# A change to a kernel

A Trainium2 kernel in raw Bass. Each change is traced through the code before it is run; then its result is given, and at the end why.

## The inputs

From the reference program:

~~~python
kernel_name = 'mk_decoder_postln_d1_seqx_r4_7f9eba'
~~~

The reference program's inputs, by name, type and shape:

~~~text
x: float32 [32, 112, 256]
ctx_1024: float32 [32, 375, 256]
mask_BxSxS2_ff0: float32 [32, 112, 375]
L0_attn_norm1_w: float32 [256]
L0_attn_in_proj_w: float32 [1064, 256]
L0_attn_conv_w: float32 [544, 1, 4]
L0_attn_conv_b: float32 [544]
L0_attn_A_param: float32 [8, 16]
L0_attn_dt_bias: float32 [8]
L0_attn_D_skip: float32 [8]
L0_attn_out_proj_w: float32 [256, 512]
L0_attn_out_proj_b: float32 [256]
L0_attn_norm2_w: float32 [256]
L0_attn_fc1_w: float32 [1024, 256]
L0_attn_fc1_b: float32 [1024]
L0_attn_fc2_w: float32 [256, 1024]
L0_attn_fc2_b: float32 [256]
L0_xattn_ln_g: float32 [256]
L0_xattn_ln_b: float32 [256]
L0_xattn_cln_g: float32 [256]
L0_xattn_cln_b: float32 [256]
L0_xattn_Wq: float32 [256, 1024]
L0_xattn_Wkv: float32 [256, 128]
L0_xattn_Wout: float32 [1024, 256]
L0_xattn_W1: float32 [256, 2048]
L0_xattn_W2: float32 [1024, 256]
L0_ffn_w1: float32 [1024, 256]
L0_ffn_b1: float32 [1024]
L0_ffn_w2: float32 [256, 1024]
L0_ffn_b2: float32 [256]
~~~

## The kernel

This version passes the check below. Parts that the changes do not touch are left out, as marked.

~~~python
from contextlib import ExitStack
import numpy as np
import concourse.bass as bass
from concourse import mybir
FP32 = mybir.dt.float32
INT32 = mybir.dt.int32
FP16 = mybir.dt.float16
FP8 = mybir.dt.float8e4
ALU = mybir.AluOpType
ACT = mybir.ActivationFunctionType
B, S, D = 32, 112, 256
J = 375
GB = 4
NG = B // GB
T = GB * S
KD = D // 128
# ... lines 17 to 25 left out
KH = HID // 128
HA, DH = 16, 64
KA = HA * DH // 128
JT, JP = 3, 125
MAGIC = float(0x5F3759DF)
RMS_EPS, LN_EPS, BC_EPS = 1e-6, 1e-5, 1e-6
XR = 3
LOG1P = [float(c) for c in np.polynomial.chebyshev.Chebyshev.interpolate(
    lambda w: np.log1p(w) / w, 10, domain=[1e-9, 1]).convert(kind=np.polynomial.Polynomial).coef]
class Count:
    def __init__(self, sem, per, first=0, apart=None):
        self.sem, self.per, self.first, self.apart = sem, per, first, apart
    def value(self, i, k):
        return i * self.per + (k + self.first)
def hold(eng, count, i, k=0, apart=None):
    v = count.value(i, k)
    if isinstance(v, int) and v <= 0:
        return
    eng.wait_ge(count.sem, v)
    if apart is not None:
        eng.sem_inc(apart, 1)
RSQRT = 10
# ... lines 48 to 58 left out
LN = 3 * GB + 1 + RSQRT
# ... lines 60 to 65 left out
        self.nc, self.at = nc, at
# ... lines 67 to 71 left out
def mixer(nc, ctx0, PS, ident, i_in, x_dram, xm_dram, bc_roots, w):
# ... lines 73 to 106 left out
    X = sb("m_X", [S, XR, GB, D])
    bo = sb("bo", [S, D])
    bf2 = sb("bf2", [S, D])
    xs = sb("m_xs", [S, GB, D])
# ... lines 111 to 114 left out
    st = sb("m_st", [S, 80])
    rr = sb("m_rr", [S, 20])
    bn = sb("m_bn", [S, GB, 6])
    mv = sb("m_mv", [S, GB, 2])
# ... lines 119 to 122 left out
    def count(name, per):
        return Count(ctx0.enter_context(nc.semaphore(name)), per)
# ... lines 125 to 193 left out
    def token(i, b):
        return X[:, i % XR, b, :]
    def sync(sp, early_loads):
        def tokens_in(i):
            sp.dma_start(X[:, i % XR, :, :], x_dram[i * GB:(i + 1) * GB, :, :].rearrange("b s d -> s b d")).then_inc(x_in[i % XR].sem, 16)
# ... lines 199 to 201 left out
        def spread_roots(i):
            sp.wait_ge(a_rr.sem, a_rr.value(i, a_rr.per))
# ... lines 204 to 235 left out
    def tensor(pe, column_means):
        def turn_tokens(i):
            pe.wait_ge(a_nv.sem, a_nv.value(i, a_nv.per))
# ... lines 239 to 243 left out
            for k in range(KD):
                for b in range(GB):
                    last = pe.transpose(bank(tokens_at(i) + k)[:, b * S:(b + 1) * S], xs[:, b, k * 128:(k + 1) * 128], ident[0:S, 0:S])
# ... lines 247 to 268 left out
        def squared_sums(i):
            hold(pe, b_yt, i - 1, b_yt.per)
# ... lines 271 to 280 left out
        def turn_u(i):
            pe.wait_ge(a_si.sem, a_si.value(i, a_si.per))
# ... lines 283 to 288 left out
        def scan(i):
            pe.wait_ge(a_uTc.sem, a_uTc.value(i, GB))
            pe.wait_ge(a_Lm.sem, a_Lm.value(i, a_Lm.per))
            pe.wait_ge(a_R.sem, a_R.value(i, a_R.per))
# ... lines 293 to 332 left out
        def turn_mixed(i):
            pe.wait_ge(b_nv.sem, b_nv.value(i, b_nv.per))
            for k in range(KD):
                for b in range(GB):
                    last = pe.transpose(bank(turned_at(i) + k)[:, b * S:(b + 1) * S], xs[:, b, k * 128:(k + 1) * 128], ident[0:S, 0:S])
# ... lines 338 to 351 left out
        def down(i, b0=0, b1=GB):
            if b0 == 0:
                pe.wait_ge(b_yt.sem, b_yt.value(min(i + 1, LAST), b_yt.per))
# ... lines 355 to 416 left out
    def scalar(act):
# ... lines 418 to 422 left out
        def squares_a(i):
# ... lines 424 to 426 left out
            square_sums(i, lambda b: token(i, b), a_sq, st[:, 0:4])
        def scaled_a(i):
            if i == 0:
                act.wait_ge(a_r0.sem, a_r0.per)
            else:
                act.wait_ge(a_rr.sem, a_rr.value(i - 1, a_rr.per))
            hold(act, a_xt, i - 1, 1)
            hold(act, b_xt, i - 2, 1)
            for b in range(GB):
                act.activation(xs[:, b, :], token(i, b), ACT.Copy, scale=rr[:, b:b + 1]).then_inc(a_nv.sem, 1)
# ... lines 437 to 441 left out
        def squares_b(i):
            act.wait_ge(b_x1.sem, b_x1.value(i, 4))
            hold(act, a_sq, min(i + 2, NG - 1), GB)
            square_sums(i, lambda b: x1[:, i % XR, b, :], b_sq, st[:, 4:8])
# ... lines 446 to 451 left out
        def step_relu(i):
            hold(act, a_Lm, i - 1, a_Lm.per)
# ... lines 454 to 462 left out
        def bc_parts(i):
# ... lines 464 to 466 left out
            hold(act, a_si, i - 1, a_si.per)
            tanh_half(i, 0, BCa[:, 0, :], a_cv, 3)
            tanh_half(i, 1, BCa[:, 1, :], a_cv, 6)
            hold(act, a_R, i - 1, a_R.per)
# ... lines 471 to 487 left out
        def heads(i, part):
            if part == 0:
                act.wait_ge(a_L.sem, a_L.value(i, 2))
                hold(act, b_mt, i - 1, b_mt.per)
            for n in range(2 * part, 2 * part + 2):
                c, h = divmod(n, HG)
# ... lines 494 to 535 left out
        act.dma_start(X[:, 0, :, :], x_dram[0:GB, :, :].rearrange("b s d -> s b d")).then_inc(x_in[0].sem, 16)
# ... lines 537 to 565 left out
    def vector(dve, mean_weights, centred):
        def roots(i):
            sums, v, y, t = st[:, 0:8], st[:, 8:28], rr[:, :], st[:, 28:48]
# ... lines 569 to 574 left out
            dve.tensor_scalar(v[:, 16:20], mv[:, :, 1], LN_EPS, None, ALU.add).then_inc(a_rr.sem, 1)
# ... lines 576 to 578 left out
        def roots_last():
            v, y, t = st[:, 8:12], rr[:, GB:2 * GB], st[:, 28:32]
            dve.wait_ge(b_sq.sem, b_sq.value(NG - 1, GB))
            dve.tensor_scalar(v, st[:, 4:8], 1.0 / D, RMS_EPS, ALU.mult, ALU.add).then_inc(b_lr.sem, 1)
            dve.wait_ge(b_lr.sem, 1)
            rsqrt(dve, v, y, t, b_lr, 0, 1)
        def roots_result(i, k):
            v, y, t = st[:, 8:12], rr[:, 16:20], st[:, 28:32]
            dve.wait_ge(b_ln.sem, b_ln.value(i, 2 * GB))
            dve.tensor_scalar(v, mv[:, :, 1], LN_EPS, None, ALU.add).then_inc(b_lr.sem, 1)
            dve.wait_ge(b_lr.sem, b_lr.value(k, 1))
            rsqrt(dve, v, y, t, b_lr, k, 1)
        def roots_first():
            v, y, t = st[:, 8:12], rr[:, 0:4], st[:, 28:32]
            dve.wait_ge(a_sq.sem, a_sq.value(0, GB))
            dve.tensor_scalar(v, st[:, 0:4], 1.0 / D, RMS_EPS, ALU.mult, ALU.add).then_inc(a_r0.sem, 1)
            dve.wait_ge(a_r0.sem, 1)
            rsqrt(dve, v, y, t, a_r0, 0, 1)
        def scaled_b(i):
            hold(dve, a_xt, min(i + 1, NG - 1), 1)
            for b in range(GB):
                dve.tensor_scalar(xs[:, b, :], x1[:, i % XR, b, :], rr[:, GB + b:GB + b + 1], None, ALU.mult).then_inc(b_nv.sem, 1)
# ... lines 601 to 625 left out
        def softplus(i):
            dve.wait_ge(a_abs.sem, a_abs.value(i, 2))
            hold(dve, a_ch, i - 1, a_ch.per)
# ... lines 629 to 652 left out
        def scale_bc(i):
# ... lines 654 to 657 left out
            dve.wait_ge(a_dt.sem, a_dt.value(i, a_dt.per))
# ... lines 659 to 662 left out
        def left(i):
            dve.wait_ge(a_ch.sem, a_ch.value(i, a_ch.per))
            dve.wait_ge(a_dB.sem, a_dB.value(i, 3))
            hold(dve, a_Lm, i - 1, a_Lm.per)
# ... lines 667 to 694 left out
        def mixed_b(i):
            hold(dve, x_out[i % XR], i // XR)
            for c in range(2):
                dve.wait_ge(b_op.sem, b_op.value(i, 2 * c + 2))
                dst = x1[:, i % XR, 2 * c:2 * c + 2, :]
                dve.tensor_tensor(dst, bank(6 + c)[0:S, :].rearrange("p (b d) -> p b d", d=D), X[:, i % XR, 2 * c:2 * c + 2, :], ALU.add).then_inc(b_x1.sem, 1)
                dve.wait_ge(b_x1.sem, b_x1.value(i, 2 * c + 1))
                dve.tensor_tensor(dst, dst, bo[:, :].unsqueeze(1).to_broadcast([S, 2, D]), ALU.add).then_inc(b_x1.sem, 1)
        def result_b(i):
# ... lines 704 to 711 left out
            norm_stats(dve, i, lambda b: x1[:, i % XR, b, :], bn, mv, b_ln, GB, ready=ready)
        def normed_result(i):
            for b in range(GB):
                dst = x1[:, i % XR, b, :]
                dve.tensor_scalar(dst, dst, mv[:, b, 0:1], rr[:, 16 + b:17 + b], ALU.subtract, ALU.mult).then_inc(b_out.sem, 1)
# ... lines 717 to 736 left out
        dve.memset(st[:, 4:8], 1.0).then_inc(s_one.sem, 1)
        dve.memset(mv[:, :, :], 1.0).then_inc(s_one.sem, 1)
# ... lines 739 to 782 left out
        def result_mean():
            for b in range(GB):
                dve.wait_ge(b_ln.sem, b_ln.value(LAST, b + 1))
                dve.bn_aggr(mv[:, b, :], bn[:, b, :]).then_inc(b_ln.sem, 1)
        return scaled_last, results, roots_result, normed_result, result_half, result_mean
    def gpsimd(pool):
        def chain(i):
            F, G = Fb[:, :, :], Gb[:, :, :]
            pool.wait_ge(a_dt.sem, a_dt.value(i, a_dt.per))
# ... lines 792 to 816 left out
        def right(i):
            F = Fb[:, :, :].rearrange("p c (b j l) -> p c b j l", b=GB, l=Q)
            G = Gb[:, :, :].rearrange("p c (b j l) -> p c b j l", b=GB, l=Q)
            pool.wait_ge(a_ch.sem, a_ch.value(i, a_ch.per))
# ... lines 821 to 834 left out
            hold(pool, b_mt, i - 1, b_mt.per)
# ... lines 836 to 854 left out
        def residuals_b(i):
            pool.wait_ge(b_nv.sem, b_nv.value(i, b_nv.per))
            for c in range(2):
                dst = x1[:, i % XR, 2 * c:2 * c + 2, :]
                pool.tensor_tensor(dst, dst, X[:, i % XR, 2 * c:2 * c + 2, :], ALU.add).then_inc(b_r.sem, 1)
# ... lines 860 to 865 left out
        pool.memset(gm[:, 1], 0.0).then_inc(s_zero.sem, 1)
        pool.wait_ge(s_zero.sem, 4)
        pool.wait_ge(s_acol.sem, 2)
        chain(0)
        right(0)
        for i in range(NG):
            if i + 1 < NG:
                chain(i + 1)
                right(i + 1)
            if i + 1 == NG:
                pool.wait_ge(s_w2.sem, 5 * 16)
            residuals_b(i)
    return sync, tensor, scalar, vector, gpsimd
ROWS = 128
NP = HA // 2 * S // ROWS
STEPS = GB * NP
U = 2 * STEPS
SLOT = 4
MISC = (6, 7, 4, 5)
# ... lines 885 to 891 stand in the diff
JW = JC * BLK
AHEAD_BY = 2
RING = NP + AHEAD_BY
V_AT, V_TAKEN = (1, 2), 3
V_BANKS = (2, 3, 4, 5)
UP_BANKS = (0, 2, 3, 4)
# ... lines 898 to 904 stand in the diff
def schedule():
    at = {(p, s): [] for p in range(STEPS) for s in "XY"}
    at[0, "X"] += [("query", 4), ("query", 5)]
    at[1, "X"] += [("query", 6)]
    at[2, "X"] += [("query", 7)]
    at[6, "X"] += [("gate", 0)]
    at[6, "Y"] += [("value", 0)]
    at[7, "X"] += [("gate", 1)]
    at[7, "Y"] += [("value", 1)]
    at[10, "X"] += [("gate", 2)]
    at[11, "X"] += [("value", 2)]
    at[13, "X"] += [("gate", 4)]
    at[13, "Y"] += [("back", 0), ("back", 1), ("value", 3)]
    at[14, "X"] += [("value", 4)]
    at[14, "Y"] += [("gate", 5)]
    at[15, "X"] += [("value", 5)]
    at[16, "X"] += [("gate", 6)]
    at[17, "X"] += [("value", 6)]
    at[17, "Y"] += [("gate", 7)]
    at[18, "X"] += [("value", 7)]
    at[19, "X"] += [("ftoken", 0), ("ftoken", 1)]
# ... lines 926 to 930 left out
    at[25, "X"] += [("token", 0), ("token", 1)]
    at[25, "Y"] += [("down", 0)]
    at[26, "X"] += [("query", 0)]
    at[26, "Y"] += [("down", 1)]
    at[27, "X"] += [("query", 1), ("query", 2)]
    at[27, "Y"] += [("query", 3)]
    for b in range(GB):
        at[(b - 1) % GB * NP + NP - 2, "Y" if b == 3 else "X"].insert(0, ("kv", b))
    return at
def schedule_first(at):
    first = {place: [piece for piece in at[place] if piece[0] not in ("gate", "value")] for place in at}
# ... lines 942 to 952 left out
START = [("token", 0), ("token", 1), ("mlp", 0), ("mlp", 1), ("query", 0), ("mlp", 2), ("query", 1), ("mlp", 3), ("query", 2),
# ... lines 954 to 959 left out
SEAT = {"gate": (3, 3) + (1,) * 6, "value": (2, 2, 2) + (0,) * 5, "out": (1, 0), "kv": (2, 2, 2, 1), "query": (1, 0, 1, 2, 3, 2, 0, 0),
        "back": (2, 3), "ftoken": (2, 3), "token": (2, 3), "down": (0, 0), "up": (0, 1) * 4}
# ... lines 962 to 965 left out
def ordered(it):
    at = AT_FIRST if it == 0 else AT
    return [(p, piece) for p in range(STEPS) for s in "XY" for piece in at[p, s]
            if not (it == 0 and piece in BEHIND) and not (it == NG - 1 and piece in AHEAD)]
WHERE = {it: {piece: p for p, piece in ordered(it)} for it in range(NG)}
def last_on(it, k, before):
# ... lines 972 to 974 left out
    return last_on(it - 1, k, STEPS) if it > 0 else None
class Seats:
    def __init__(self):
        body, opening = ([x for p in range(STEPS) for s in "XY" for x in at[p, s] if x[0] != "out" or x[2] == KA - 1] for at in (AT, AT_FIRST))
        self.start, _ = self.places(STARTED, True)
        self.first, n0 = self.places([("start",) + x for x in STARTED] + [x for x in opening if x not in BEHIND])
        self.body, self.per = self.places(body)
        self.last, _ = self.places([x for x in body if x not in AHEAD])
        self.base = [n0[k] - self.per[k] for k in range(SEATS)]
    def places(self, order, start=False):
        n, at = [0] * SEATS, {}
# ... lines 986 to 990 left out
    def before(self, it, piece):
# ... lines 992 to 996 left out
        if it == NG - 1:
            return k, self.base[k] + (NG - 1) * self.per[k] + self.last[piece]
        return k, it * self.per[k] + (self.base[k] + self.body[piece])
def norm_stats(dve, i, src, bn, mv, done, width, k0=0, ready=lambda b: None):
    for b in range(width):
        ready(b)
        dve.bn_stats(bn[:, b, :], src(b)).then_inc(done.sem, 1)
    for b in range(width):
        dve.wait_ge(done.sem, done.value(i, k0 + b + 1))
        dve.bn_aggr(mv[:, b, :], bn[:, b, :]).then_inc(done.sem, 1)
def norm_root(dve, i, mv, st, done, width, k0=0):
    v, y, t = st[:, 0:width], st[:, width:2 * width], st[:, 2 * width:3 * width]
    dve.wait_ge(done.sem, done.value(i, k0 + 2 * width))
    dve.tensor_scalar(v, mv[:, 0:width, 1], LN_EPS, None, ALU.add).then_inc(done.sem, 1)
    dve.wait_ge(done.sem, done.value(i, k0 + 2 * width + 1))
    rsqrt(dve, v, y, t, done, i, k0 + 2 * width + 1)
def norm_apply(dve, src, dst, mv, st, done, width):
    y = st[:, width:2 * width]
    for b in range(width):
        dve.tensor_scalar(dst(b), src(b), mv[:, b, 0:1], y[:, b:b + 1], ALU.subtract, ALU.mult).then_inc(done.sem, 1)
def attention(nc, ctx0, PS, apart, ident, xm_dram, ctx_dram, ctx_turned, roots_dram, mask_dram, out_dram, w):
    sb = Arena(nc, ARENA_AT)
    cx = sb("x_cx", [JP, JT, D])
    cols = sb("x_cols", [128, 8])
    fb1 = sb("f_b1", [128, KH])
    st = sb("x_st", [128, 64])
    bn = sb("x_bn", [128, 4 * GB, 6])
    mv = sb("x_mv", [128, 4 * GB, 2])
# ... lines 1025 to 1027 left out
    X = sb("X", [S, XB, GB, D])
# ... lines 1029 to 1032 left out
    xs = sb("x_xs", [S, GB, D])
# ... lines 1034 to 1036 left out
    cT = sb("x_cT", [128, KD, J])
    rb = sb("x_rb", [128, J])
# ... lines 1039 to 1053 left out
    so = sb("x_so", [S, GB, D])
    OT.append(sb("x_OT1", [128, GB, KA * S]))
    wo = sb("x_wo", [128, KA, D])
    w2 = sb("x_w2", [128, KH, D])
    fw1 = sb("f_w1", [128, KD, HID])
    assert sb.at <= ARENA_END
    def count(name, per, first=0):
        return Count(ctx0.enter_context(nc.semaphore(name)), per, first, apart)
    ln_g, ln_b, cg, cb = (cols[:, 2 * n:2 * n + 2] for n in range(4))
    fw2 = ff[:, :, 0:D]
    oq = th[0:S, :, :].rearrange("p k t -> p (k t)").bitcast(FP16)[:, 0:GB * D].rearrange("p (b d) -> p b d", d=D)
    l_q = count("x_lq", 0)
    l_kv = count("x_lkv", 0)
    l_x = [count(f"x_lx{n}", 16) for n in range(XB)]
    l_w1 = count("x_lw1", 0)
    l_w2 = count("x_lw2", 0)
    l_up = count("f_lup", 0)
    l_down = count("f_ldown", 0)
    s_half = count("x_half", 0)
    s_q = count("f_q", 0)
    l_cx = count("x_lcx", 16 * GB)
    l_ct = count("x_lct", 16 * GB)
    l_va = [count(f"x_lva{n}", VPARTS * 16 * GB // 2) for n in range(2)]
    c_t = count("c_t", GB)
    l_rs = count("x_lrs", 16 * GB)
    l_rb = count("x_lrb", 16 * GB)
    w_col = count("w_col", 0)
    w_mean = count("w_mean", 0)
    w_done = count("w_done", 0)
    l_mk = [count(f"x_lmk{n}", 16 * STEPS // SLOT) for n in range(SLOT)]
# ... lines 1084 to 1092 stand in the diff
    h_e = count("h_e", U)
    h_r = count("h_r", STEPS)
    h_n = count("h_n", U)
    h_t = count("h_t", U)
    h_o = count("h_o", GB)
# ... lines 1098 to 1106 stand in the diff
    t_bk = count("t_bk", 1)
    t_so = count("t_so", 1)
    t_ln = count("t_ln", HLN)
    t_ft = count("t_ft", 1)
    t_fx = count("t_fx", 1)
    t_up = count("t_up", KH)
    t_hq = count("t_hq", KH)
    t_dn = count("t_dn", 1)
    t_s = count("t_s", 1)
    t_fl = count("t_fl", HLN)
    t_out = count("t_out", 16)
    def bank(n):
        return PS[:, n, :]
    def token(ap, i, b):
        return ap[:, i % XB, b, :]
    def vacant(eng, it, piece):
        k, n = seats.before(it, piece)
        if n > 0:
            eng.wait_ge(free[k].sem, n)
        if k >= 2:
            b, r = divmod(WHERE[it][piece], NP)
# ... lines 1128 to 1130 left out
    def filled(eng, it, piece):
        k, n = seats.before(it, piece)
        eng.wait_ge(full[k].sem, n + 1)
        return bank(MISC[k]), free[k].sem
# ... lines 1135 to 1137 left out
    def back(i, p, n):
        return (i, p - n) if p >= n else (i - 1, p - n + STEPS)
    def tile_of(p):
        b, n = divmod(p, NP)
        return (n + NP - AHEAD_BY * (b % 2)) % NP
    def place_of(p):
        return tile_of(p) + AHEAD_BY * (p // NP % 2)
# ... lines 1145 to 1152 left out
    def held_by(it, b):
        return it + 1 if b == 0 else it
# ... lines 1155 to 1171 left out
        for k in range(KD):
            dve.scalar_tensor_tensor(out=wkv[:, k, :], in0=wkv[:, k, :], scalar=cg[:, k:k + 1], in1=bank(4)[:, 0:2 * DH],
                                     op0=ALU.mult, op1=ALU.subtract).then_inc(w_done.sem, 1)
        dve.tensor_copy(kvb[:, :], bank(4)[:, 2 * DH:2 * DH + 1]).then_inc(w_done.sem, 1)
    def sync(sp, mlp):
        def masks(i, p):
            b, r = p // NP, tile_of(p)
            hold(sp, h_m, i, 2 * (p - SLOT) + 2)
            src = mask_dram[i * GB + b, Q * r:Q * r + ROWS, :]
            sp.dma_start(mk[:, p % SLOT, :], src).then_inc(l_mk[p % SLOT].sem, 16)
        def contexts(i, b):
            sp.dma_start(cx[:, :, :], ctx_dram[i * GB + b, :, :].rearrange("(p t) d -> p t d", p=JP)).then_inc(l_cx.sem, 16)
        def turned_in(i, b):
            sp.dma_start(cT[:, :, :], ctx_turned[i * GB + b, :, :].rearrange("(k p) j -> p k j", p=128)).then_inc(l_ct.sem, 16)
        def values(i, b):
            sp.wait_ge(c_t.sem, c_t.value(i, b + 1))
            hold(sp, h_o, i, b - 1)
            for a in range(RB):
                for k in range(DH // BLK):
# ... lines 1191 to 1200 stand in the diff
        def group(it, first=False, last=False):
            for p in range(STEPS):
                if p == 15 and not first and not last:
                    sp.wait_ge(o_s.sem, o_s.value(it, 0))
                    tokens_in(it + 1)
                if p == 6 and it >= 2:
                    result(it - 2)
                if p + 3 < STEPS:
                    masks(it, p + 3)
                elif not last:
                    masks(it + 1, p + 3 - STEPS)
                if first and p == 3:
                    tokens_out(LAST - 1)
                if first and p == MLP_NORM + 2:
                    tokens_out(LAST)
                if first and p == MLP_NORM + 4:
                    for i in range(NG - XR, NG):
                        stored(i)
                    for dst, src in ((w2[:, :, :], w["x_w2"]), (wo[:, :, :], w["x_wo"])):
                        sp.dma_start(dst, src).then_inc(l_w2.sem, 16)
                    for dst, src in ((fw1[:, :, :], w["f_w1"]), (fb1[:, :], w["f_b1"])):
                        sp.dma_start(dst, src).then_inc(l_up.sem, 16)
                b, r = divmod(p, NP)
                if last and b == GB - 1:
                    continue
                n, g = (b + 1) % GB, it + (b + 1) // GB
                if r == 1:
                    filled(sp, made_in(it, b), ("kv", b))
                    turned_in(g, n)
                if r == 2:
                    roots_out(g, n)
                    if g + (n + 1) // GB < NG:
                        contexts(g + (n + 1) // GB, (n + 1) % GB)
                if r == 3:
                    roots_in(g, n)
                if r == NP - 1:
                    values(g, n)
# ... lines 1238 to 1244 stand in the diff
        tokens_in(0)
        contexts(0, 0)
        scanned()
        sp.dma_start(wq[:, :, :], w["x_wq"]).then_inc(l_q.sem, 16)
        turned_in(0, 0)
        for p in range(3):
            masks(0, p)
        for dst, src in ((fw2[:, :, :], w["f_w2"]), (fb2[:, :], w["f_b2"])):
            sp.dma_start(dst, src).then_inc(l_down.sem, 16)
        stored(1)
        tokens_in(1)
        mixed()
        sp.dma_start(w1[:, :, :], w["x_w1"]).then_inc(l_w1.sem, 16)
        roots_out(0, 0)
        contexts(0, 1)
        roots_in(0, 0)
        tokens_out(LAST - 2)
        values(0, 0)
        group(0, first=True)
        for it in range(1, NG - 1):
            group(it)
        group(NG - 1, last=True)
        for h in range(2):
            b0 = (NG - 1) * GB + GH * h
            sp.wait_ge(t_fl.sem, t_fl.value(h, HLN))
            sp.dma_start(out_dram[b0:b0 + GH, :, :].rearrange("b s d -> s b d"), xs[:, pair_of(h), :]).then_inc(t_out.sem, 16)
# ... lines 1271 to 1278 stand in the diff
            for n in range(2) if p == 0 else (p + 1,) if p < NP else ():
                emptied(pe, i - 1 if n < QUERIES or i == 0 else i, ("query", n))
            if p % NP == 0:
                emptied(pe, made_in(i, b), ("kv", b))
            hold(pe, h_m, i, 2 * p)
            for e in range(2):
                rows = slice(DH * e, DH * e + DH)
                pe.matmul(bank(e)[:, 0:J], qT[rows, b, r * ROWS:(r + 1) * ROWS], kT[rows, b % 2, :], start=True, stop=True).then_inc(h_s.sem, 1)
        def times_v(i, b, part):
            if part == 0:
                it, p = (i, (b + 1) * NP + V_AT[0]) if b < GB - 1 else (i + 1, V_AT[0])
                for k in (2, 3) if it < NG else ():
                    user = last_on(it, k, p)
                    if user is not None:
                        emptied(pe, *user)
                pe.wait_ge(l_va[b % 2].sem, l_va[b % 2].value(i, VPARTS * 16 * (b // 2 + 1)))
                pe.wait_ge(h_t.sem, h_t.value(i, 2 * NP * (b + 1)))
                hold(pe, o_c, i, RB * b)
            places = slice(AHEAD_BY * (b % 2), AHEAD_BY * (b % 2) + NP)
            for c in range(JC // len(V_AT) * part, JC // len(V_AT) * (part + 1)):
                for a in range(RB):
                    rows = slice(BLK * a, BLK * a + BLK)
                    for e in range(2):
                        last = pe.matmul(bank(V_BANKS[a])[DH * e:DH * e + DH, 0:NP * BLK], va[rows, b % 2, c, :], blocks[rows, places, e, c, :],
# ... lines 1303 to 1305 left out
        def out_part(it, c, n):
# ... lines 1307 to 1312 left out
            for m in range(2 * n, 2 * n + 2):
                k, at = m % KA, slice(c * 128, (c + 1) * 128)
                lhs, rhs = (w2[:, k, at], ff[:, k, :]) if m < KH else (wo[:, k, at], OT[(it - 1) % 2][:, :, k * S:(k + 1) * S])
# ... lines 1316 to 1325 left out
        def tokens(it, piece, src):
            to, done = vacant(pe, it, piece)
            k = piece[-1]
            for b in range(GB):
                last = pe.transpose(to[:, b * S:(b + 1) * S], src[:, b, k * 128:(k + 1) * 128], ident[0:S, 0:S])
            last.then_inc(done, 1)
        def part(it, piece):
            kind, n = piece[0], piece[-1]
            if kind == "out":
                out_part(it, piece[1], n)
            elif kind == "back":
                if n == 0:
                    for c in range(KD):
                        emptied(pe, it, ("out", c, KA - 1))
                to, done = vacant(pe, it, piece)
                for b in (2 * n, 2 * n + 1):
                    for c in range(KD):
                        at = (b % 2) * D + c * 128
                        last = pe.transpose(to[0:S, at:at + 128], oT[:, c, b * S:(b + 1) * S], ident[:, :])
# ... lines 1345 to 1351 stand in the diff
                    for k in range(KD):
                        emptied(pe, it, ("token", k))
                up_tile(it, piece, wq, n * 128, xn)
            elif kind == "gate":
                up_tile(it, piece, w1, HID + n * 128, xn)
            elif kind == "value":
# ... lines 1358 to 1364 stand in the diff
                    for k in range(KD):
                        emptied(pe, it, ("ftoken", k))
                up_tile(it, piece, fw1, n * 128, fxn)
            elif kind == "down":
                if n == 0:
                    for m in (KH - 2, KH - 1):
                        emptied(pe, it, ("up", m))
                to, done = vacant(pe, it, piece)
                for b in range(2):
                    at = (2 * n + b) * S
                    for k in range(KH):
# ... lines 1376 to 1382 stand in the diff
                last.then_inc(done, 1)
        def group(it, first=False, last=False):
            for p in range(STEPS):
                scores(it, p)
                if first and p == MLP_SUM[1] + 1:
                    result_taken(LAST)
                parts(it, p, "X", first, last)
                if p % NP in V_AT and (p >= NP or not first):
                    i, at = back(it, p, NP)
                    times_v(i, at // NP, V_AT.index(p % NP))
                parts(it, p, "Y", first, last)
                if first and p in MLP_DOWN:
                    if p == MLP_DOWN[0]:
                        result_taken(LAST - 1)
                    down_token(MLP_DOWN.index(p))
                if last and p >= STEPS - 3:
                    early(p)
        def end_out(h, c, k0, k1):
            if h == 0 and c == 0 and k0 == 0:
# ... lines 1402 to 1410 left out
            for m in range(k0, k1):
                k, at = m % KA, slice(c * 128, (c + 1) * 128)
                lhs, rhs = (w2[:, k, at], half(ff[:, k, :], h)) if m < KH else (wo[:, k, at], OT[(NG - 1) % 2][:, pair_of(h), k * S:(k + 1) * S])
# ... lines 1414 to 1427 left out
        def end_turn(h):
            to = bank(6)
            pe.wait_ge(t_ln.sem, t_ln.value(h, HLN))
            for k in range(KD):
                for b in range(GH):
                    at = k * TH + b * S
                    last = pe.transpose(to[:, at:at + S], xs[:, GH * h + b, k * 128:(k + 1) * 128], ident[0:S, 0:S])
# ... lines 1435 to 1455 left out
        def early(p):
            if p == STEPS - 3:
                end_out(0, 0, 0, KH + KA)
            elif p == STEPS - 2:
# ... lines 1460 to 1463 left out
        def parts(it, p, slot, first, last):
            if first and p == W1_AT and slot == "X":
# ... lines 1466 to 1477 left out
        group(0, first=True)
        pe.wait_ge(l_w2.sem, 2 * 16)
        pe.wait_ge(s_half.sem, 1)
        pe.wait_ge(l_up.sem, 2 * 16)
        pe.wait_ge(s_q.sem, 2)
        for it in range(1, NG - 1):
# ... lines 1484 to 1499 left out
    def scalar(act, mlp):
# ... lines 1501 to 1510 left out
        def heads_out(i, b):
            if b == 0 and i >= 2:
                filled(act, i - 1, ("out", KD - 1, KA - 1))
            act.wait_ge(h_o.sem, h_o.value(i, b + 1))
            for a in range(RB):
                act.activation(OT[i % 2][:, b, :].rearrange("p (r a x) -> p r a x", a=RB, x=BLK)[:, :, a, :],
                               bank(V_BANKS[a])[:, 0:NP * BLK].rearrange("p (r x) -> p r x", x=BLK), ACT.Copy).then_inc(o_c.sem, 1)
        def part(it, piece):
            kind, n = piece[0], piece[-1]
            if kind == "token":
                src, done = filled(act, it, piece)
# ... lines 1522 to 1524 left out
            elif kind == "query":
                src, done = filled(act, it, piece)
# ... lines 1527 to 1529 left out
            elif kind == "gate":
                src, _ = filled(act, it, piece)
                if n == 0:
                    hold(act, f_s, it - 1, 0)
# ... lines 1534 to 1536 left out
            elif kind == "ftoken":
                src, done = filled(act, it, piece)
                act.activation(fxn[:, n, :], src[:, 0:T], ACT.Copy).then_inc(done, 1)
            elif kind == "up":
                src, done = filled(act, it, piece)
                if n == 0 and it > 1:
                    filled(act, it - 1, ("down", 1))
                act.activation(hq[:, n, :], src[:, 0:T], ACT.Relu, bias=fb1[:, n:n + 1], saturate=False).then_inc(done, 1)
            elif kind == "kv":
                src, done = filled(act, it, piece)
                hold(act, h_s, held_by(it, n), 2 * NP * (n - 1))
                act.activation(kT[0:DH, n % 2, :], src[0:DH, 0:J], ACT.Identity, bias=kvb[0:DH, :])
                act.wait_ge(c_v.sem, c_v.value(held_by(it, n), n + 1))
                act.activation(kT[DH:2 * DH, n % 2, :], src[0:DH, 0:J], ACT.Identity, bias=kvb[0:DH, :]).then_inc(done, 1)
            elif kind == "out" and n == KA - 1:
                src, done = filled(act, it, piece)
                if piece[1] == 0 and it > 1:
                    filled(act, it - 1, ("back", 1))
# ... lines 1555 to 1559 left out
        def group(it, first=False, last=False):
            for p in range(STEPS):
# ... lines 1562 to 1564 left out
                if p % NP == V_TAKEN and (p >= NP or not first):
                    i, at = back(it, p, NP)
                    heads_out(i, at // NP)
                parts(it, p, "X", first, last)
                parts(it, p, "Y", first, last)
                if last and p >= STEPS - 2:
                    end_out(0, p - (STEPS - 2))
        def end_out(h, c):
            if h == 0 and c == 0:
                filled(act, NG - 1, ("back", 1))
# ... lines 1575 to 1579 left out
        def end_up(h, n0, n1):
            for n in range(n0, n1):
                if h == 0 and n == 0:
                    filled(act, NG - 1, ("down", 1))
# ... lines 1584 to 1592 left out
        group(0, first=True)
        act.wait_ge(l_up.sem, 2 * 16)
        for it in range(1, NG - 1):
            group(it)
        group(NG - 1, last=True)
        scaled(NG - 1, STEPS - 1)
# ... lines 1599 to 1606 left out
    def vector(dve, mlp):
        x_bn, c_bn, o_bn, f_bn = (bn[:, GB * n:GB * n + GB, :] for n in range(4))
        x_mv, c_mv, o_mv, f_mv = (mv[:, GB * n:GB * n + GB, :] for n in range(4))
        x_st, c_st, o_st, f_st = (st[:, 16 * n:16 * n + 12] for n in range(4))
        def highest(i, p):
            k = 2 * (p % SLOT)
            dve.wait_ge(l_mk[p % SLOT].sem, l_mk[p % SLOT].value(i, 16 * (p // SLOT + 1)))
            for e in range(2):
                u = 2 * p + e
                dve.wait_ge(h_s.sem, h_s.value(i, u + 1))
                hold(dve, h_t, i, u + 1 - 2 * SLOT)
                dve.tensor_tensor_reduce(pr[:, k + e, 0:J], bank(e)[:, 0:J], mk[:, p % SLOT, :], -1.0, 3.0e38, ALU.add, ALU.min,
                                         mx[:, k + e:k + e + 1]).then_inc(h_m.sem, 1)
        def divide(i, p):
            k = 2 * (p % SLOT)
            dve.wait_ge(h_e.sem, h_e.value(i, 2 * p + 2))
            dve.reciprocal(rc[:, k:k + 2], sums[:, k:k + 2]).then_inc(h_r.sem, 1)
        def turn(i, p):
            if p % NP == AHEAD_BY:
                hold(dve, h_o, i, p // NP)
            for e in range(2):
                dve.wait_ge(h_n.sem, h_n.value(i, 2 * p + e + 1))
                dve.transpose(blocks[:, place_of(p), e, :, :].rearrange("p c x -> p (c x)"), pr[:, 2 * (p % SLOT) + e, :]).then_inc(h_t.sem, 1)
        def context_norm(it, b, stage):
# ... lines 1631 to 1644 stand in the diff
                dve.wait_ge(l_x[i % XB].sem, l_x[i % XB].value(i // XB + 1, 0))
                norm_stats(dve, i, lambda b: token(X, i, b), x_bn[0:S], x_mv[0:S], x_ln, GB)
# ... lines 1647 to 1670 stand in the diff
                dve.wait_ge(x_th.sem, x_th.value(it, n + 1))
                src, done = filled(dve, it, piece)
                if n == 0 and it >= 1:
                    dve.wait_ge(o_ff.sem, o_ff.value(it, 0))
                dve.scalar_tensor_tensor(out=ff[:, n, :], in0=th[:, n % 2, :], scalar=1.0, in1=src[:, 0:T], op0=ALU.add, op1=ALU.mult).then_inc(done, 1)
            elif kind == "value":
                src, done = filled(dve, it, piece)
                emptied(dve, it, ("gate", n))
                dve.tensor_tensor(ff[:, n, :], ff[:, n, :], src[:, 0:T], ALU.mult).then_inc(done, 1)
            elif kind == "kv":
                src, _ = filled(dve, it, piece)
                dve.tensor_scalar(vT[DH:2 * DH, 0:J], src[DH:2 * DH, 0:J], kvb[DH:2 * DH, :], None, ALU.add).then_inc(c_v.sem, 1)
                dve.wait_ge(c_v.sem, c_v.value(held_by(it, n), n + 1))
                last = n - 1 if n > 0 else GB - 1
                if held_by(it, n) > 0 or n > 0:
                    at = held_by(it, n) if n > 0 else held_by(it, n) - 1
                    dve.wait_ge(l_va[last % 2].sem, l_va[last % 2].value(at, VPARTS * 16 * (last // 2 + 1)))
                dve.transpose(vT[0:DH, :], vT[DH:2 * DH, :]).then_inc(c_t.sem, 1)
            elif kind == "back":
                i = it - 1
                src, done = filled(dve, it, piece)
                if n == 0:
                    hold(dve, f_out, i)
                dve.tensor_tensor(so[:, 2 * n:2 * n + 2, :], src[0:S, :].rearrange("p (b d) -> p b d", d=D), X[:, i % XB, 2 * n:2 * n + 2, :], ALU.add).then_inc(done, 1)
                emptied(dve, it, piece)
                dve.sem_inc(o_s.sem, 1)
            elif kind == "down":
                i = it - 1
                src, done = filled(dve, it, piece)
                o = oq[:, 2 * n:2 * n + 2, :]
                dve.tensor_tensor(o, src[0:S, :].rearrange("p (b d) -> p b d", d=D), fb2q[:, :].unsqueeze(1).to_broadcast([S, 2, D]), ALU.add).then_inc(done, 1)
                emptied(dve, it, piece)
                dve.tensor_tensor(so[:, 2 * n:2 * n + 2, :], o, so[:, 2 * n:2 * n + 2, :], ALU.add).then_inc(f_s.sem, 1)
        def end_back(h):
            dve.wait_ge(t_bk.sem, t_bk.value(h, 1))
            dve.tensor_tensor(xs[:, pair_of(h), :], bank(6)[0:S, :].rearrange("p (b d) -> p b d", d=D), X[:, (NG - 1) % XB, pair_of(h), :], ALU.add).then_inc(t_so.sem, 1)
            dve.wait_ge(t_so.sem, t_so.value(h, 1))
        def end_norm(h, stage):
            bn_h, mv_h, st_h = o_bn[0:S, pair_of(h), :], o_mv[0:S, pair_of(h), :], o_st[0:S, 6 * h:6 * h + 6]
            if stage == 0:
                norm_stats(dve, h, lambda b: xs[:, GH * h + b, :], bn_h, mv_h, t_ln, GH)
            elif stage == 1:
                norm_root(dve, h, mv_h, st_h, t_ln, GH)
            else:
                norm_apply(dve, lambda b: xs[:, GH * h + b, :], lambda b: xs[:, GH * h + b, :], mv_h, st_h, t_ln, GH)
        def end_down(h):
            dve.wait_ge(t_dn.sem, t_dn.value(h, 1))
            o = oq[:, pair_of(h), :]
            dve.tensor_tensor(o, bank((7, 1)[h])[0:S, :].rearrange("p (b d) -> p b d", d=D), fb2q[:, :].unsqueeze(1).to_broadcast([S, GH, D]), ALU.add).then_inc(t_s.sem, 1)
            dve.wait_ge(t_s.sem, t_s.value(2 * h, 1))
            dve.tensor_tensor(xs[:, pair_of(h), :], o, xs[:, pair_of(h), :], ALU.add).then_inc(t_s.sem, 1)
            dve.wait_ge(t_s.sem, t_s.value(2 * h, 2))
            bn_h, mv_h, st_h = f_bn[0:S, pair_of(h), :], f_mv[0:S, pair_of(h), :], f_st[0:S, 6 * h:6 * h + 6]
            norm_stats(dve, h, lambda b: xs[:, GH * h + b, :], bn_h, mv_h, t_fl, GH)
            norm_root(dve, h, mv_h, st_h, t_fl, GH)
            norm_apply(dve, lambda b: xs[:, GH * h + b, :], lambda b: xs[:, GH * h + b, :], mv_h, st_h, t_fl, GH)
        def parts(it, p, slot, first, last):
            for piece in (AT_FIRST if first else AT)[p, slot]:
                if not (first and piece in BEHIND) and not (last and piece in AHEAD):
                    part(it, piece)
        def group(it, first=False, last=False):
            for p in range(STEPS):
                highest(it, p)
# ... lines 1734 to 1743 stand in the diff
                if first and p == MLP_SUM[1]:
                    result_mean()
                if first and p == MLP_ROOT:
                    roots_result(LAST, 3)
                if first and p == MLP_NORM:
                    normed_result(LAST)
                if first and p == 5:
                    dve.wait_ge(l_down.sem, 2 * 16)
                    dve.tensor_copy(fw2q[:, :, :], fw2, saturate=False).then_inc(s_q.sem, 1)
                    dve.tensor_copy(fb2q[:, :], fb2[:, :]).then_inc(s_q.sem, 1)
# ... lines 1754 to 1760 stand in the diff
                for stage in (FINAL_LAST if last else FINAL).get(p, ()) if not first else ():
                    final_norm(it - 1, stage)
                divide(it, p)
        dve.memset(vT[DH:2 * DH, J:JW], 0.0)
        dve.memset(pr[:, :, J:JW], 0.0)
        dve.sem_inc(f_s.sem, f_s.first)
        dve.sem_inc(f_out.sem, f_out.first)
        scaled_last, results, roots_result, normed_result, result_half, result_mean = mlp
        tokens_norm(-1, 0)
        tokens_norm(-1, 1)
        scaled_last()
        tokens_norm(-1, 2)
# ... lines 1773 to 1779 stand in the diff
        context_norm(0, 1, 0)
        group(0, first=True)
        for it in range(1, NG - 1):
            group(it)
        group(NG - 1, last=True)
        turn(NG - 1, STEPS - 1)
        end_back(0)
        end_norm(0, 0)
        end_norm(0, 1)
        end_norm(0, 2)
        end_back(1)
        for stage in range(3):
            end_norm(1, stage)
        end_down(0)
        end_down(1)
    return sync, tensor, scalar, vector, gpsimd, early_loads, column_means, mean_weights, centred
def program(nc, x, ctx_dram, ctx_turned, mask_dram, w, out):
    xm = nc.dram_tensor("x_mixed", (B, S, D), FP32, kind="Internal").ap()
    bc_roots = nc.dram_tensor("bc_roots", (S, 2 * GB), FP32, kind="Internal").ap()
    roots = nc.dram_tensor("context_roots", (JP, JT), FP32, kind="Internal").ap()
# ... lines 1800 to 1887 left out
~~~

## The check

Each version is built for the chip and then run in the instruction-level simulator with its race detector on. The run must end, and the outputs must be finite and agree with the reference within bounds. A version can fail by a data race, a semaphore race, a deadlock, NaN or inf, wrong values, a read of memory that it has not written, or a refusal by the build. The simulator fills memory that was never written with NaN and refuses most reads of bytes that still belong to an earlier tile.

## Change 1, to the kernel above

~~~diff
--- before.py
+++ after.py
@@ -885,7 +885,7 @@
 SEATS = len(MISC)
 XB = 2
 RESULT, TOKENS, TOKENS_FIRST = (16, 17, 18), (20, 23, 24), (16, 17, 20)
-FINAL, FINAL_NEXT, FINAL_LAST = {STEPS - 1: (0,)}, {2: (1,), 4: (2,)}, {STEPS - 2: (0,), STEPS - 1: (1, 2)}
+FINAL, FINAL_NEXT, FINAL_LAST, FINAL_AT = {STEPS - 1: (0,)}, {2: (1,)}, {STEPS - 2: (0,), STEPS - 1: (1,)}, 4
 BLK = 32
 RB = ROWS // BLK
 JC = 12
@@ -898,7 +898,6 @@
 CONTEXT = (0, 1, 4)
 VPARTS = RB * DH // BLK
 CROOT = 2 * JT + 1 + RSQRT
-CLN = CROOT + KD
 GH = GB // 2
 TH = GH * S
 HLN = 3 * GH + 1 + RSQRT
@@ -1084,9 +1083,11 @@
     full = [count(f"x_full{n}", 0) for n in range(SEATS)]
     free = [count(f"x_free{n}", 0) for n in range(SEATS)]
     seats = Seats()
-    x_ln = count("x_ln", LN)
+    x_ln = count("x_ln", LN - GB)
+    x_nm = count("x_nm", GB)
     x_th = count("x_th", KH)
-    c_ln = count("c_ln", GB * CLN)
+    c_ln = count("c_ln", GB * CROOT)
+    c_nm = count("c_nm", GB * KD)
     c_v = count("c_v", GB)
     h_s = count("h_s", U)
     h_m = count("h_m", U)
@@ -1098,9 +1099,11 @@
     o_c = count("o_c", RB * GB)
     o_s = count("o_s", 2)
     o_ff = count("o_ff", 1)
-    o_ln = count("o_ln", LN)
+    o_ln = count("o_ln", LN - GB)
+    o_nm = count("o_nm", GB)
     f_s = count("f_s", 2, 1)
-    f_ln = count("f_ln", LN)
+    f_ln = count("f_ln", LN - GB)
+    f_nm = count("f_nm", GB)
     f_out = count("f_out", 16, 1)
     t_o = count("t_o", KD)
     t_oT = count("t_oT", KD)
@@ -1191,10 +1194,11 @@
                     sp.dma_start(va[BLK * a:BLK * a + BLK, b % 2, :, BLK * k:BLK * k + BLK],
                                  vT[BLK * k:BLK * k + BLK, :].rearrange("p (c x) -> p c x", x=BLK)).then_inc(l_va[b % 2].sem, 16)
         def roots_out(i, b):
-            sp.wait_ge(c_ln.sem, c_ln.value(i, CLN * b + CROOT))
+            sp.wait_ge(c_ln.sem, c_ln.value(i, CROOT * (b + 1)))
             sp.dma_start(roots_dram[:, :], st[0:JP, 16 + JT:16 + 2 * JT]).then_inc(l_rs.sem, 16)
         def roots_in(i, b):
             sp.wait_ge(l_rs.sem, l_rs.value(i, 16 * (b + 1)))
+            hold(sp, c_nm, i, KD * b)
             sp.dma_start(rb[:, :], roots_dram[:, :].rearrange("p t -> (p t)").unsqueeze(0).to_broadcast([128, J])).then_inc(l_rb.sem, 16)
         def tokens_in(i):
             sp.dma_start(X[:, i % XB, :, :], xm_dram[i * GB:(i + 1) * GB, :, :].rearrange("b s d -> s b d")).then_inc(l_x[i % XB].sem, 16)
@@ -1238,7 +1242,7 @@
             if last:
                 result(it - 1)
         def result(i):
-            sp.wait_ge(f_ln.sem, f_ln.value(i, LN))
+            sp.wait_ge(f_nm.sem, f_nm.value(i, GB))
             sp.dma_start(out_dram[i * GB:(i + 1) * GB, :, :].rearrange("b s d -> s b d"), so[:, :, :]).then_inc(f_out.sem, 16)
         tokens_out, stored, scanned, mixed = mlp
         stored(0)
@@ -1271,8 +1275,42 @@
         sp.wait_ge(f_out.sem, f_out.value(NG - 1, 0))
         sp.wait_ge(t_out.sem, t_out.value(2, 0))
     def gpsimd(pool):
-        pool.wait_ge(l_w2.sem, 2 * 16)
-        pool.tensor_scalar(w2[:, :, :], w2[:, :, :], 0.5, None, ALU.mult).then_inc(s_half.sem, 1)
+        x_mv, o_mv, f_mv = (mv[0:S, GB * n:GB * n + GB, :] for n in (0, 2, 3))
+        x_st, o_st, f_st = (st[0:S, 16 * n:16 * n + 12] for n in (0, 2, 3))
+        def context_scaled(it, b):
+            i = held_by(it, b)
+            pool.wait_ge(l_ct.sem, l_ct.value(i, 16 * (b + 1)))
+            pool.wait_ge(l_rb.sem, l_rb.value(i, 16 * (b + 1)))
+            for k in range(KD):
+                pool.tensor_tensor(cT[:, k, :], cT[:, k, :], rb[:, :], ALU.mult).then_inc(c_nm.sem, 1)
+        def tokens_normed(it):
+            i = it + 1
+            pool.wait_ge(x_ln.sem, x_ln.value(i, x_ln.per))
+            filled(pool, it - 1, ("token", 1))
+            norm_apply(pool, lambda b: token(X, i, b), lambda b: xs[:, b, :], x_mv, x_st, x_nm, GB)
+        def result_normed(i):
+            pool.wait_ge(o_ln.sem, o_ln.value(i, o_ln.per))
+            norm_apply(pool, lambda b: so[:, b, :], lambda b: so[:, b, :], o_mv, o_st, o_nm, GB)
+        def final_normed(i):
+            pool.wait_ge(f_ln.sem, f_ln.value(i, f_ln.per))
+            norm_apply(pool, lambda b: so[:, b, :], lambda b: so[:, b, :], f_mv, f_st, f_nm, GB)
+        context_scaled(-1, 0)
+        for it in range(NG):
+            first, last = it == 0, it == NG - 1
+            for p in range(STEPS):
+                b, r = divmod(p, NP)
+                if r == CONTEXT[2] and not (last and b == GB - 1):
+                    context_scaled(it, (b + 1) % GB)
+                if p == FINAL_AT and it >= 2:
+                    final_normed(it - 2)
+                if p == RESULT[2] and not first:
+                    result_normed(it - 1)
+                if p == (TOKENS_FIRST if first else TOKENS)[2] and not last:
+                    tokens_normed(it)
+                if first and p == STEPS - 1:
+                    pool.wait_ge(l_w2.sem, 2 * 16)
+                    pool.tensor_scalar(w2[:, :, :], w2[:, :, :], 0.5, None, ALU.mult).then_inc(s_half.sem, 1)
+        final_normed(NG - 2)
     def tensor(pe, mlp):
         def scores(i, p):
             b, r = p // NP, tile_of(p)
@@ -1345,7 +1383,7 @@
                 last.then_inc(done, 1)
             elif kind == "token":
                 if n == 0:
-                    pe.wait_ge(x_ln.sem, x_ln.value(it + 1, LN))
+                    pe.wait_ge(x_nm.sem, x_nm.value(it + 1, GB))
                 tokens(it, piece, xs)
             elif kind == "query":
                 if n == 0:
@@ -1358,7 +1396,7 @@
                 up_tile(it, piece, w1, n * 128, xn)
             elif kind == "ftoken":
                 if n == 0:
-                    pe.wait_ge(o_ln.sem, o_ln.value(it - 1, LN))
+                    pe.wait_ge(o_nm.sem, o_nm.value(it - 1, GB))
                 tokens(it, piece, so)
             elif kind == "up":
                 if n == 0:
@@ -1376,7 +1414,7 @@
                         last = pe.matmul(to[0:S, b * D:(b + 1) * D], hq[:, k, at:at + S], fw2q[:, k, :], start=(k == 0), stop=(k == KH - 1))
                 last.then_inc(done, 1)
             elif kind == "kv":
-                pe.wait_ge(c_ln.sem, c_ln.value(held_by(it, n), CLN * (n + 1)))
+                pe.wait_ge(c_nm.sem, c_nm.value(held_by(it, n), KD * (n + 1)))
                 to, done = vacant(pe, it, piece)
                 for k in range(KD):
                     last = pe.matmul(to[:, 0:J], wkv[:, k, :], cT[:, k, :], start=(k == 0), stop=(k == KD - 1))
@@ -1631,14 +1669,9 @@
             i = held_by(it, b)
             if stage == 0:
                 dve.wait_ge(l_cx.sem, l_cx.value(i, 16 * (b + 1)))
-                norm_stats(dve, i, lambda t: cx[:, t, :], c_bn[0:JP], c_mv[0:JP], c_ln, JT, CLN * b)
+                norm_stats(dve, i, lambda t: cx[:, t, :], c_bn[0:JP], c_mv[0:JP], c_ln, JT, CROOT * b)
             elif stage == 1:
-                norm_root(dve, i, c_mv[0:JP], c_st[0:JP], c_ln, JT, CLN * b)
-            else:
-                dve.wait_ge(l_ct.sem, l_ct.value(i, 16 * (b + 1)))
-                dve.wait_ge(l_rb.sem, l_rb.value(i, 16 * (b + 1)))
-                for k in range(KD):
-                    dve.tensor_tensor(cT[:, k, :], cT[:, k, :], rb[:, :], ALU.mult).then_inc(c_ln.sem, 1)
+                norm_root(dve, i, c_mv[0:JP], c_st[0:JP], c_ln, JT, CROOT * b)
         def tokens_norm(it, stage):
             i = it + 1
             if stage == 0:
@@ -1647,24 +1680,17 @@
             elif stage == 1:
                 norm_root(dve, i, x_mv[0:S], x_st[0:S], x_ln, GB)
             else:
-                if it >= 0:
-                    filled(dve, it - 1, ("token", 1))
-                norm_apply(dve, lambda b: token(X, i, b), lambda b: xs[:, b, :], x_mv[0:S], x_st[0:S], x_ln, GB)
+                norm_apply(dve, lambda b: token(X, i, b), lambda b: xs[:, b, :], x_mv[0:S], x_st[0:S], x_nm, GB)
         def result_norm(i, stage):
             if stage == 0:
                 norm_stats(dve, i, lambda b: so[:, b, :], o_bn[0:S], o_mv[0:S], o_ln, GB, ready=lambda b: dve.wait_ge(o_s.sem, o_s.value(i, b // 2 + 1)))
             elif stage == 1:
                 norm_root(dve, i, o_mv[0:S], o_st[0:S], o_ln, GB)
-            else:
-                hold(dve, f_s, i, 0)
-                norm_apply(dve, lambda b: so[:, b, :], lambda b: so[:, b, :], o_mv[0:S], o_st[0:S], o_ln, GB)
         def final_norm(i, stage):
             if stage == 0:
                 norm_stats(dve, i, lambda b: so[:, b, :], f_bn[0:S], f_mv[0:S], f_ln, GB, ready=lambda b: dve.wait_ge(f_s.sem, f_s.value(i, b // 2 + 1)))
             elif stage == 1:
                 norm_root(dve, i, f_mv[0:S], f_st[0:S], f_ln, GB)
-            else:
-                norm_apply(dve, lambda b: so[:, b, :], lambda b: so[:, b, :], f_mv[0:S], f_st[0:S], f_ln, GB)
         def part(it, piece):
             kind, n = piece[0], piece[-1]
             if kind == "gate":
@@ -1734,10 +1760,10 @@
                 if p >= 1 or not first:
                     turn(*back(it, p, 1))
                 b, r = divmod(p, NP)
-                if r in CONTEXT and not (last and b == GB - 1) and not (first and p == 0):
+                if r in CONTEXT[:2] and not (last and b == GB - 1) and not (first and p == 0):
                     context_norm(it, (b + 1) % GB, CONTEXT.index(r))
                 at = TOKENS_FIRST if first else TOKENS
-                if p in at and not last:
+                if p in at[:2] and not last:
                     tokens_norm(it, at.index(p))
                 if first and p in MLP_SUM:
                     result_half(MLP_SUM.index(p))
@@ -1754,7 +1780,7 @@
                     dve.wait_ge(s_q.sem, 2)
                 parts(it, p, "X", first, last)
                 parts(it, p, "Y", first, last)
-                if not first and p in RESULT:
+                if not first and p in RESULT[:2]:
                     result_norm(it - 1, RESULT.index(p))
                 for stage in FINAL_NEXT.get(p, ()) if it >= 2 else ():
                     final_norm(it - 2, stage)
@@ -1773,7 +1799,6 @@
         for stage in range(2):
             context_norm(-1, 0, stage)
         results()
-        context_norm(-1, 0, 2)
         roots_result(LAST - 1, 2)
         normed_result(LAST - 1)
         part(-1, ("kv", 0))
~~~

### Trace

1. The diff, in its order.
- `FINAL_NEXT` and `FINAL_LAST` lose stage 2; `FINAL_AT = 4` is added.
- `CLN` is removed.
- `x_ln`, `o_ln` and `f_ln` shrink to `LN - GB`, and `c_ln` to `GB * CROOT`. New counts are `x_nm`, `o_nm`, `f_nm` (GB each) and `c_nm` (GB*KD).
- `roots_out` gets a new value, and `roots_in` a hold on `c_nm`.
- `result` waits on `f_nm`.
- gpsimd takes over scaling `cT` and the three applies on `xs` and `so`, and halves `w2` at the end of group 0.
- PE waits move to `x_nm`, `o_nm` and `c_nm`.
- Vector loses stage 2 of each norm, with its waits on `l_ct`, `l_rb`, token 1 and `f_s`.
- The calls are cut to `[:2]`, and `context_norm(-1, 0, 2)` goes.

2. Do the counts add up? `norm_stats` gives 8 increments at width 4, and `norm_root` gives 1 + 10, so 19. LN is 3*4+1+10 = 23, and 23-4 = 19. For contexts 2*3+1+10 = 17 = CROOT. `roots_out(i, b)` waits for `17*(b+1)` past i*68, and the stats of b start at k0 = 17b. Both agree.

3. Are the gpsimd operands legal? `cT`, `rb`, `X`, `xs`, `so`, `mv`, `st` and `w2` are all SBUF tensors, and none of them lies in PSUM. Each op is elementwise with in-place or separate output, and those of `norm_apply` take [P,1] scalars. Consecutive pool ops in `norm_apply` touch different b, so no Q7 core reads what another has just written. This closes.

4. `x_nm` is incremented by vector for i = 0 and by pool afterwards. Can the increments mix? Pool's `tokens_normed(0)` does `filled(pool, -1, ("token", 1))`, which follows the PE wait for `x_nm` = 4. The wait for 4 is passed before pool's first increment, so there is no semaphore race. The same wait protects `xs` from being overwritten while PE still reads it.

5. Does losing the context stage on vector drop an ordering? Vector used to wait on `l_rb` before rewriting `c_st`, which the `roots_out` DMA reads. In a middle trip, b = 1: roots for n = 2 come at r = 1, and `("kv", 2)` at p = 7+5 = 12. There vector does `filled`; PE made it after `c_nm` for n = 2; pool had waited on `l_rb`; sp had waited on `l_rs` before issuing that. Vector's next stage 1 is at p = 15, so `c_st` is safe. `rb` is guarded by `hold(sp, c_nm, i, KD * b)`, and `cT` by `filled(sp, ..., ("kv", b))` before `turned_in`.

6. Does pool's program order make a cycle? At p = 18 pool scales context 3, then does `result_normed`, which needs `o_ln` stage 1 at vector p = 17. PE needs `o_nm` at p = 19. At p = 24 (p = 20 in group 0) pool does `tokens_normed`; its roots come at p = 23 (17), and PE's token comes at 25 in the normal schedule. Context scaling at r = 4 precedes kv at r = 5. `w2` is halved at p = 27 of group 0, and its two loads are issued by sp inside that group without any wait on `s_half`. PE and pool both advance; no cycle appears on the printed lines.

7. What of the removed `hold(dve, f_s, i, 0)`? The `so` sums of group i are written only after `hold(dve, f_out, i)`. That needs the store of i-1, which waited on `f_nm`, which followed both downs of i-1. Pool waits on `o_ln`, so every earlier `so` access is ordered.

8. Can the statistics be overwritten while pool reads them? For x: vector's next stage 0 is at p = 20 of the next group, after gates whose PE tiles follow the token transposes, which waited on `x_nm`. For o: `("down", n)` on vector follows ftoken, which waited on `o_nm`; the next `result_norm` is later, and so is `end_norm`, which rewrites `o_mv` and `o_st`. For f in the middle: `final_norm(i, 0)` at p = 27 follows the back piece whose `hold(dve, f_out, i)` implies that `f_nm` for i-1 is complete. These three close.

9. The last f trip is i = NG-2 = 6. At it = 7 vector runs `final_norm(6, 0)` at p = 26 and stage 1 at p = 27, reaching `f_ln` = 7*19 = 133. Pool then runs `final_normed(NG - 2)`, reading `f_mv` for b = 0..3 and y = `f_st[:, 4:8]`.

10. Who next writes those bytes? After the group, vector calls `turn`, the two `end_back`s with their `end_norm`s, then `end_down(0)`. There `f_mv[0:S, pair_of(h), :]` is written by `bn_aggr` in `norm_stats`, and `norm_root` with `f_st[0:S, 0:6]` and width 2 writes columns 0..5. Pool reads columns 4 and 5 as y for b = 0 and 1. `end_down(1)` writes `f_mv` of b = 2, 3 and columns 6..11, which hold y for b = 2, 3. These are the same bytes, not only the same tensor.

11. Does anything order pool's reads before these writes? Only `result(6)` on sp waits for `f_nm` = 28, then stores `so` and increments `f_out`. Vector's last `hold(dve, f_out, 6)` is in the back piece and covers stores up to group 5. The other printed `f_out` wait is sp's final one. `end_down` waits on `t_dn`, `t_s` and `t_fl`. `t_dn` comes from PE, whose tail uses `t_ln`, `xs`, `OT`, `ff` and `w2`; the tail transposes read `xs` or `oT`, not `so`. Nothing printed makes PE or scalar wait for pool after `o_nm` of group 6. Some tail lines are left out, but the changed `f_nm` has exactly one waiter in the diff, and omitted lines are unchanged and cannot name it. An omitted wait on `f_out` would be the only other path, and none is printed in the end functions.

12. Did the old code need such a wait? Stage 2 ran on vector ahead of `end_down`, and vector's own waits between them, on `t_so` and `t_ln`, already covered it. The Trainium skill's overview says that engines have their own instruction streams and synchronize only through semaphores, so moving the read to pool makes this an unordered write after read.

13. The weighing: counts, first-trip handover, context buffers and middle trips are closed by chains through PE and `f_out`. The last trip leaves pool's reads of `f_mv` and `f_st` against vector's writes in `end_down(0)` with no edge. The long tail may keep the values right in time, but a race detector goes by ordering. The forecast is a data race at the tail.

Verdict before the run: it fails with a data race (chance of passing: 12 in 100).

### Result

The version failed with a data race.

~~~text
RaceCondition: Single-core race (core 0)
WRITE(x_mv_100) without proper synchronization with prior op READ(x_mv_100) which is Pool instruction #715, but this WRITE is only synchronized with Pool instructions through #714.
Prior Instruction I-21905 :  PL TensorScalarPtr wait:S[f_ln]>=133 out=[dt.float32@x_so_130_set:[[1024, 112], [1, 256]]] in=[dt.float32@x_so_130_set:[[1024, 112], [1, 256]], dt.float32@x_mv_100_set+24:[[32, 112], [1, 1]], dt.float32@x_st_98_set+52:[[64, 112], [1, 1]]] op0=AluOpType.subtract reverse0=False op1=AluOpType.mult reverse1=False apply_transpose=False is_tensor_scalar_addr=False is_scalar_tensor_tensor=False is_tensor_tensor_scan=False negate_second_output=False  update:S[f_nm]++1
Current Instruction I-20732 : DVE BNStatsAggregate wait:S[t_fl]>=1 out=[dt.float32@x_mv_100_set+24:[[32, 112], [1, 2]]] in=[dt.float32@x_bn_99_set+72:[[96, 112], [1, 6]]]  update:S[t_fl]++1
~~~

## Trying a fix

Steps 9 to 11 found this: Pool #715, started by `f_ln` >= 133, reads `x_mv` +24; vector's `bn_aggr` behind `t_fl` >= 1 overwrites it, ordered only through #714. Vector needs all 28 `f_nm` increments before `end_down(0)`; one wait there also covers `f_st` and `end_down(1)`.

~~~diff
--- before.py
+++ after.py
@@ -1816,4 +1816,5 @@
         for stage in range(3):
             end_norm(1, stage)
+        dve.wait_ge(f_nm.sem, f_nm.value(NG - 2, GB))
         end_down(0)
         end_down(1)
~~~

The value is 6*4 + 4 = 28, the final total of `f_nm`, so all four reads of `f_mv` and `f_st` finish before either `end_down` writes. Pool needs only `f_ln` = 133, which vector has already produced in the group, so no cycle arises. No tile or semaphore is added. The remaining risk is a second fault in the tail that the race report hid; the printed chains through `o_nm` and the last token pieces make that unlikely. Chance of passing: 88 in 100.

The patched version passed the check.

The run confirms that the added wait ends the race and that no second fault showed; the patched version was not run on a chip. The patch cures the fault. "Vector needs all 28" before `end_down(0)` overstates: 26 cover b = 0 and 1, and 28 is needed for `end_down(1)`. The wait stands earlier than it must, since the two sums in `end_down(0)` wait too and touch none of those bytes; just before its `norm_stats` would also do.

## Why change 1 failed

The deciding rule: a read moved to another engine keeps no order against later writes on the engine that it left, unless a semaphore supplies it. It comes from the Trainium skill's overview: engines synchronize only through semaphores, and unsynced access to the same memory is a real hazard. Before the change, the apply ran on Vector ahead of the tail, and Vector's own waits there, on `t_so` and `t_ln`, ordered it before the writes of `end_down`. The order is missing on a chip too; whether the long tail would hide it is not run.

The trace in hindsight. The forecast was right. Step 11 decided it, with steps 9 and 10. Step 1's summary overstates: Vector does not lose stage 2 of each norm, since `tokens_norm` keeps it for the opening call `tokens_norm(-1, 2)`, as step 4 itself uses. Step 6's "its two loads" are the loads of `w2` and `wo` that `l_w2` counts. Neither touches the forecast.

The recount agrees: 19 and 17 increments per norm, 28 for `f_nm`, and `f_out` at 6·16 + 1 = 97, which covers stores of groups 0 to 5. Step 11 left open an omitted wait on `f_out` in the tail; the message settles that none ordered Vector behind the Pool read. The closures of steps 4 to 8 agree with the pass of the patched version, which added only the one wait. Steps 4 and 6 leaned partly on left-out schedule lines for the opening and group 0.

To carry over. When a read moves to another engine, list every later writer of its operands, the small ones too, here the mean and root tiles. For each writer, in the loop and in the epilogue, check that a wait orders it after the moved read, either directly or through a chain of other engines or DMAs.
